# A change to a kernel

A Trainium2 kernel in raw Bass. Each change is traced through the code before it is run; then its result is given, and at the end why.

## The inputs

From the reference program:

~~~python
kernel_name = 'mk_adaln_ffn_d2_seqx_r8_ae1ce8'
~~~

The reference program's inputs, by name, type and shape:

~~~text
x: float32 [64, 32, 512]
cond_128: float32 [64, 128]
fside_S_0: float32 [32]
L0_cond_W0: float32 [128, 128]
L0_cond_b0: float32 [128]
L0_cond_W1: float32 [128, 128]
L0_cond_b1: float32 [128]
L0_cond_W2: float32 [128, 8]
L0_cond_b2: float32 [8]
L0_cond_weight: float32 [8, 32, 32, 1]
L0_cond_bias_k: float32 [8, 32]
L0_ffn_gate_q: int32 [1376, 512]
L0_ffn_gate_scale: float32 [1376]
L0_ffn_gate_A: float32 [512, 32]
L0_ffn_gate_B: float32 [32, 1376]
L0_ffn_up_q: int32 [1376, 512]
L0_ffn_up_scale: float32 [1376]
L0_ffn_up_A: float32 [512, 32]
L0_ffn_up_B: float32 [32, 1376]
L0_ffn_down_q: int32 [512, 1376]
L0_ffn_down_scale: float32 [512]
L0_ffn_down_A: float32 [1376, 32]
L0_ffn_down_B: float32 [32, 512]
L1_cond_weight: float32 [32, 8, 9]
L1_cond_c_weight: float32 [32, 128]
L1_ffn_weight: float32 [512, 512]
~~~

## The kernel

This version passes the check below. Parts that the changes do not touch are left out, as marked.

~~~python
from contextlib import ExitStack
import concourse.bass as bass
from concourse import mybir
F32 = mybir.dt.float32
F32R = mybir.dt.float32r
BF16 = mybir.dt.bfloat16
I32 = mybir.dt.int32
U16 = mybir.dt.uint16
ACT = mybir.ActivationFunctionType
ALU = mybir.AluOpType
AX_X = mybir.AxisListType.X
P = 128
B, S, H = 64, 32, 512
TOKENS = B * S
I = 1376
R = 32
EXPERTS = 8
TAPS, PAD = 9, 4
CONV_GROUPS = 4
Q_ZERO, Q_STEP, LR_SCALE = 7.5, 0.005, 0.02
FP8_MAX, AMAX_MIN = 448.0, 1e-12
HC = H // P
IC = -(-I // P)
GROUPS = TOKENS // P
GB = P // S
TILE = 512
TILES = TOKENS // TILE
TG = TILE // P
PAIRS = B // 2
CG = S // CONV_GROUPS
RING = 8
STACKED = 3
# ... lines 33 to 41 stand in the diff
        def sb(name, shape, dt, stack=ctx):
            return stack.enter_context(nc.sbuf_tensor(name, shape, dt))
        def sem(name):
            return ctx.enter_context(nc.semaphore(name))
        ps = ctx.enter_context(nc.psum_tensor("ps", [P, 8, 512], F32))
        x_nat = sb("x_nat", [P, GROUPS, H], F32)
        conv_wt = sb("conv_wt", [P, TAPS, P], F32R)
        ctx_bias = sb("ctx_bias", [P, PAIRS], F32)
        ident = sb("ident", [P, P], F32)
        ones = sb("ones", [P, P], F32)
# ... lines 52 to 57 left out
        gate_b4 = sb("gate_b4", [P, I], F32R)
        up_b4 = sb("up_b4", [P, I], F32R)
        down_b4 = sb("down_b4", [P, H], F32R)
# ... lines 61 to 64 left out
        mix = sb("mix", [P, GROUPS, P], F32)
# ... lines 66 to 69 left out
        up_sc = sb("up_sc", [P, IC], F32)
        t_part = sb("t_part", [P, 2, R], F32)
        t_rep = sb("t_rep", [P, 2, 4, R], F32)
        t4d = sb("t4d", [P, 2, P], F32R)
        phase1 = ExitStack()
        gate_w = sb("gate_w", [P, HC * I], F32R, phase1)
        up_w = sb("up_w", [P, HC * I], F32R, phase1)
        h_hi = sb("h_hi", [P, IC, TILE], F32R, phase1)
        h_lo = sb("h_lo", [P, IC, TILE], F32R, phase1)
# ... lines 79 to 91 stand in the diff
        probs = sb("probs", [B, EXPERTS], F32, early)
        att = sb("att", [B, EXPERTS], F32, early)
# ... lines 94 to 100 stand in the diff
        stage_gate_b = sb("stage_gate_b", [P, I], F32, early)
        stage_up_b = sb("stage_up_b", [P, I], F32, early)
        stage_down_b = sb("stage_down_b", [P, H], F32, early)
        stage_down_a = sb("stage_down_a", [P, IC, R], F32, early)
        stage_conv = sb("stage_conv", [P, TAPS, CG], F32, early)
        stage_mask = sb("stage_mask", [P, 2 * CONV_GROUPS], F32, early)
# ... lines 107 to 112 stand in the diff
        conv_part = sb("conv_part", [64, 2, H], F32, phase2)
        z_buf = sb("z_buf", [P, 2, H], F32, phase2)
        ffn_f = sb("ffn_f", [P, HC * H], F32, phase2)
        ffn_q = sb("ffn_q", [P, HC * H], BF16, phase2)
        v16 = sb("v16", [P, 2, H], BF16, phase2)
        e16 = sb("e16", [P, 2, H], BF16, phase2)
        m16 = sb("m16", [P, 2, H], BF16, phase2)
        v_plus = sb("v_plus", [P, 2, H], F32, phase2)
        q_raw = sb("q_raw", [P, 2, H], BF16, phase2)
# ... lines 122 to 124 left out
        cond_in = sem("cond_in")
        mixw_in = sem("mixw_in")
        x_in = [sem(f"x_in{t}") for t in range(TILES)]
        lr_in = sem("lr_in")
        lrb_in = sem("lrb_in")
# ... lines 130 to 135 left out
        const_set = sem("const_set")
        mix_zero = sem("mix_zero")
        h0_mm, h0_act = sem("h0_mm"), sem("h0_act")
        h1_mm, h1_act = sem("h1_mm"), sem("h1_act")
        logit_mm = sem("logit_mm")
        soft = sem("soft")
        exp_done = sem("exp_done")
        att_tr = sem("att_tr")
        att_ready = sem("att_ready")
        mix_mm = sem("mix_mm")
        mix_ready = sem("mix_ready")
        aggb_mm, aggb_ready = sem("aggb_mm"), sem("aggb_ready")
# ... lines 148 to 151 left out
        lrb_hi, lrb_ready = sem("lrb_hi"), sem("lrb_ready")
        down_hi, down_ready = sem("down_hi"), sem("down_ready")
# ... lines 154 to 157 left out
        p_mm, p_hi_ready, p_lo_ready = sem("p_mm"), sem("p_hi_ready"), sem("p_lo_ready")
# ... lines 159 to 162 left out
        silu_ready, h_ready = sem("silu_ready"), sem("h_ready")
        h_hi_ready, h_lo_ready = sem("h_hi_ready"), sem("h_lo_ready")
        down_mm = sem("down_mm")
        part_ready, rep_ready, rep_tr = sem("part_ready"), sem("rep_ready"), sem("rep_tr")
# ... lines 167 to 173 stand in the diff
        wmax, wmax_tr, wsc_mm = sem("wmax"), sem("wmax_tr"), sem("wsc_mm")
        xmax, xmax_tr, xsc_mm = sem("xmax"), sem("xmax_tr"), sem("xsc_mm")
        scales_ready = sem("scales_ready")
        v_ready, exp_ready, m_ready = sem("v_ready"), sem("exp_ready"), sem("m_ready")
# ... lines 178 to 181 left out
        slots = [("gate", ic) if m == 0 else ("up", ic) for ic in range(IC) for m in range(2)]
# ... lines 183 to 192 left out
        def slot_weights(n):
            kind, ic = slots[n]
            w = {"gate": gate_w[:], "up": up_w[:], "down": down_w[:].rearrange("p c n -> p (c n)")}[kind]
            return w[:, H * ic:H * ic + slot_width(n)]
        def bank(ic, n):
            return 4 * (ic % 2) + n
        split_buf = [a_buf[:, 1, :], b_buf[:, 1, :], a_buf[:, 0, :], b_buf[:, 0, :]]
        p_hi, p_lo = h_hi[:, IC - 2, :], h_lo[:, IC - 2, :]
        t4 = [h_hi[:, IC - 1, :], h_lo[:, IC - 1, :]]
        def plain(ap):
# ... lines 203 to 219 stand in the diff
                    sp.wait_ge(q_ready, n - RING + 1)
                sp.dma_start(slot(n), slot_dram(n)).then_inc(q_in[n % RING], 16)
            for n in range(4):
# ... lines 223 to 230 stand in the diff
            sp.dma_start(stage_down_a[:].rearrange("p c r -> p (c r)"), down_a).then_inc(down_in, 16)
            sp.dma_start(stage_down_b[:], down_b).then_inc(down_in, 16)
            sp.dma_start(stage_conv[:].rearrange("p t o -> p (t o)"), conv_w).then_inc(conv_in, 16)
            sp.dma_start(stage_mask[:], block_mask).then_inc(conv_in, 16)
            sp.dma_start(stage_side[:], fside).then_inc(conv_in, 16)
            sp.dma_start(stage_ctx_w[:], ctx_w).then_inc(conv_in, 16)
            for n in range(RING, 2 * IC):
                load_slot(n)
            sp.dma_start(x_nat[:, TG:2 * TG, :], x_tile(x, 1)).then_inc(x_in[1], 16)
            for n in range(2 * IC, 3 * IC):
                load_slot(n)
            sp.wait_ge(q_ready, 3 * IC)
            for t in range(2, TILES):
                sp.dma_start(x_nat[:, t * TG:(t + 1) * TG, :], x_tile(x, t)).then_inc(x_in[t], 16)
            sp.wait_ge(down_mm, TILES * TG)
            sp.dma_start(ffn_f[:], ffn_w).then_inc(ffn_in, 16)
            for g in range(GROUPS):
                sp.wait_ge(o_ready, g + 1)
                sp.dma_start(out[g * P:(g + 1) * P, :], o_buf[:, g % 4, :]).then_inc(out_done[g % 4], 16)
            for n in range(4):
                sp.wait_ge(out_done[n], 16 * GROUPS // 4)
# ... lines 252 to 272 stand in the diff
                    for g in range(t * TG, (t + 1) * TG):
                        last = mm(ps[:, c, (g % TG) * P:(g % TG + 1) * P], x_nat[:, g, c * P:(c + 1) * P],
                                  mix[:, g, :], start=True, stop=True)
                    last.then_inc(cond_mm, 1)
                    yield
            def down_low_rank_turn(t, j):
                n = t * TG + j
                pe.wait_ge(rep_ready, n + 1)
                nc.tensor.transpose(ps[:, 6 + j % 2, P:2 * P], t_rep[:, j % 2].rearrange("p m r -> p (m r)"),
                                    ident[:]).then_inc(rep_tr, 1)
            def down_low_rank(t, j):
                n = t * TG + j
                pe.wait_ge(t4d_hi_ready, n + 1)
                pe.wait_ge(t4d_lo_ready, n + 1)
                mm(ps[:, 6 + j % 2, :], t4d[:, j % 2, :], down_b4[:], start=True, stop=True).then_inc(down_l_mm, 1)
            def down(t, j):
                if j == 0:
                    pe.wait_ge(u_ready, t * IC + IC - 1)
                    if t == 0:
                        pe.wait_ge(down_ready, 1)
                if j >= 2:
                    pe.wait_ge(y_ready, t * TG + j - 1)
                for ic in range(IC):
                    k = width(ic)
                    if j == 0:
                        pe.wait_ge(h_lo_ready, t * IC + ic + 1)
                        if t == 0:
                            pe.wait_ge(q_ready, 2 * IC + ic + 1)
# ... lines 301 to 304 left out
                    for part in (h_hi, h_lo):
# ... lines 306 to 308 left out
                        last = mm(ps[:, 6 + j % 2, 0:2 * R], lhs,
                                  down_a_w[0:k, ic].rearrange("p m r -> p (m r)"), start=first, stop=end)
                last.then_inc(down_mm, 1)
            def quantised(t, ic, m):
# ... lines 313 to 316 left out
                for c in range(HC):
                    for part in (x1_hi, x1_lo):
                        last = mm(ps[0:k, bank(ic, 2 * m), :], w[:, H * ic + c * k:H * ic + (c + 1) * k],
                                  part[:, c, :], start=c == 0 and part is x1_hi, stop=c == HC - 1 and part is x1_lo)
                last.then_inc(q_mm, 1)
            def low_rank(t, ic, m):
# ... lines 323 to 340 stand in the diff
            last.then_inc(ctx_mm, 1)
            pe.wait_ge(aggb_ready, TILES)
            pe.wait_ge(ctx_ready, 1)
            for t in range(TILES):
                if t == 0:
                    pe.wait_ge(lra_ready, 1)
                pe.wait_ge(x1_hi_ready, (t + 1) * HC)
                pe.wait_ge(x1_lo_ready, (t + 1) * HC)
                for c in range(HC):
                    for part in (x1_hi, x1_lo):
                        last = mm(ps[:, bank(0, 1), :], lr_a_w[:, c].rearrange("p m v r -> p (m v r)"),
                                  part[:, c, :], start=c == 0 and part is x1_hi,
                                  stop=c == HC - 1 and part is x1_lo)
                last.then_inc(p_mm, 1)
# ... lines 355 to 357 left out
                if t > 0:
                    down_low_rank(t - 1, TG - 1)
                quantised(t, 0, 1)
                pe.wait_ge(p_hi_ready, t + 1)
                pe.wait_ge(p_lo_ready, t + 1)
                if t > 0:
                    pe.wait_ge(y_ready, t * TG)
                for m in range(2):
                    mm(ps[:, bank(1, 2 * m + 1), :], sel[:, m, :], p_hi, start=True, stop=False)
                    mm(ps[:, bank(1, 2 * m + 1), :], sel[:, m, :], p_lo, start=False, stop=True).then_inc(sel_mm, 1)
# ... lines 368 to 374 stand in the diff
                    low_rank(t, 0, m)
                low_rank(t, 1, 0)
                low_rank(t, 1, 1)
                for ic in range(2, IC):
                    pe.wait_ge(u_ready, t * IC + ic - 1)
# ... lines 380 to 382 left out
                down(t, 0)
                down(t, 1)
                down(t, 2)
                if t + 1 < TILES:
# ... lines 387 to 394 stand in the diff
                if g >= 2:
                    pe.wait_ge(tt_ready, g - 1)
                for c in range(HC):
                    last = nc.tensor.transpose(ps[:, 4 + g % 2, c * P:(c + 1) * P],
                                               z_buf[:, g % 2, c * P:(c + 1) * P], ident[:])
                last.then_inc(z_tr, 1)
            def spread_scale(maxima, tr_sem, row_sem, mm_sem, col, row):
# ... lines 402 to 404 left out
                mm(ps[:, 7, 0:2], ones[0:1, :], small[0:1, row:row + 2], start=True, stop=True).then_inc(mm_sem, 1)
            for p in range(PAIRS):
                pe.wait_ge(stack_hi_ready, p + 1)
                pe.wait_ge(stack_lo_ready, p + 1)
                if p >= 4:
                    pe.wait_ge(z_ready, p - 3)
                for k in range(TAPS):
# ... lines 412 to 417 stand in the diff
                    spread_scale(wmax, wmax_tr, wmax, wsc_mm, GROUPS, 0)
            turn(GROUPS - 1)
            spread_scale(xmax, xmax_tr, xmax, xsc_mm, GROUPS + 1, 8)
            pe.wait_ge(ffn_ready, HC)
            for g in range(GROUPS):
# ... lines 423 to 425 left out
                for c in range(HC):
                    last = mm(ps[:, g % 4, :], q_fp8[:, g % 2, c * P:(c + 1) * P], ffn_q[:, c * H:(c + 1) * H],
                              start=c == 0, stop=c == HC - 1)
                last.then_inc(ffn_mm, 1)
# ... lines 430 to 465 stand in the diff
            def h_high(t, ic):
                n = t * IC + ic
# ... lines 468 to 476 stand in the diff
                    act.wait_ge(scale_ready, 2)
                for ic in range(IC):
                    n = t * IC + ic
                    k = width(ic)
# ... lines 481 to 483 left out
                    activation(a_buf[0:k, ic % 2, :], ps[0:k, bank(ic, 0), :], copy,
                               scale=gate_sc[0:k, ic:ic + 1]).then_inc(ag_ready, 1)
                    act.wait_ge(q_mm, 2 * n + 2)
                    activation(b_buf[0:k, ic % 2, :], ps[0:k, bank(ic, 2), :], copy,
                               scale=up_sc[0:k, ic:ic + 1]).then_inc(au_ready, 1)
                    if ic == 0:
                        for m in range(2):
                            act.wait_ge(sel_mm, 2 * t + m + 1)
                            activation(t4[m], ps[:, bank(1, 2 * m + 1), :], copy).then_inc(t4_hi_ready, 1)
# ... lines 493 to 496 left out
                h_high(t, IC - 1)
                for j in range(TG):
                    down_part(t, j)
                    if j == 2 and t + 1 < TILES:
# ... lines 501 to 524 stand in the diff
                activation(conv_part[:, p % 2, :], ps[64:P, p % 4, :], ACT.Identity,
                           bias=ctx_bias[64:P, p:p + 1]).then_inc(part_out, 1)
                if p % 2 == 1 and p >= 3:
                    keep_turned(p // 2 - 1)
            keep_turned(GROUPS - 1)
            act.wait_ge(scales_ready, 3)
            for g in range(GROUPS):
                if g >= 2:
                    act.wait_ge(exp_ready, g - 1)
                activation(v16[:, g % 2, :].rearrange("p (c q) -> p c q", c=HC), t_t[:, :, g * P:(g + 1) * P], copy,
                           scale=small[:, 16:17]).then_inc(v_ready, 1)
# ... lines 536 to 541 stand in the diff
                    k = width(ic)
                    pool.wait_ge(h_hi_ready, n + 1)
                    nc.gpsimd.tensor_tensor(h_lo[0:k, ic, :], a_buf[0:k, ic % 2, :], plain(h_hi[0:k, ic, :]),
                                            ALU.subtract).then_inc(h_lo_ready, 1)
                    if ic == 1 and t > 0:
                        n = t * TG - 1
                        pool.wait_ge(y_ready, n + 1)
                        nc.gpsimd.tensor_tensor(x_nat[:, n, :], y_buf[:, n % 2, :], x_nat[:, n, :],
                                                ALU.add).then_inc(x2_ready, 1)
                for j in range(TG - 1 if t + 1 < TILES else TG):
                    n = t * TG + j
                    pool.wait_ge(y_ready, n + 1)
                    nc.gpsimd.tensor_tensor(x_nat[:, n, :], y_buf[:, j % 2, :], x_nat[:, n, :],
                                            ALU.add).then_inc(x2_ready, 1)
            for g in range(GROUPS):
                pool.wait_ge(v_plus_ready, g + 1)
                if g >= 2:
                    pool.wait_ge(q_fp8_ready, g - 1)
                nc.gpsimd.tensor_tensor(q_raw[:, g % 2, :], v_plus[:, g % 2, :], m16[:, g % 2, :],
                                        ALU.subtract).then_inc(q_raw_ready, 1)
        @block.vector
# ... lines 563 to 571 stand in the diff
            v.reciprocal(stat[:, 2:3], stat[:, 1:2]).then_inc(soft, 1)
            dve.wait_ge(soft, 3)
            v.tensor_scalar(att[:], probs[:], stat[:, 2:3], None, ALU.mult).then_inc(soft, 1)
            dve.wait_ge(att_tr, 1)
# ... lines 576 to 590 stand in the diff
            def split_mixed(t):
                for c in range(HC):
                    dve.wait_ge(cond_mm, t * HC + c + 1)
                    v.tensor_tensor(split_buf[c], ps[:, c, :], agg_b[:, t * TILE:(t + 1) * TILE],
                                    ALU.add).then_inc(xs_ready, 1)
                    if c > 0:
                        split_low(t, c - 1)
                split_low(t, HC - 1)
            def split_low(t, c):
                dve.wait_ge(x1_hi_ready, t * HC + c + 1)
                v.tensor_tensor(x1_lo[:, c, :], split_buf[c], plain(x1_hi[:, c, :]),
                                ALU.subtract).then_inc(x1_lo_ready, 1)
            dve.wait_ge(lra_hi, 1)
            v.tensor_tensor(lr_a_w[:, :, :, 1, :], stage_lr_a[:], plain(lr_a_w[:, :, :, 0, :]),
                            ALU.subtract).then_inc(lra_ready, 1)
# ... lines 606 to 608 left out
            split_mixed(0)
            dve.wait_ge(scale_in, 2 * 16)
            v.tensor_scalar(gate_sc[:], gate_sc[:], Q_STEP, None, ALU.mult).then_inc(scale_ready, 1)
            v.tensor_scalar(up_sc[:], up_sc[:], Q_STEP, None, ALU.mult).then_inc(scale_ready, 1)
# ... lines 613 to 633 stand in the diff
            v.tensor_tensor(full.rearrange("p (t n o) -> p t n o", t=TAPS, o=CG),
                            stage_conv[:].unsqueeze(2).to_broadcast([P, TAPS, 2 * CONV_GROUPS, CG]),
                            stage_mask[:].unsqueeze(1).unsqueeze(3).to_broadcast([P, TAPS, 2 * CONV_GROUPS, CG]),
                            ALU.mult).then_inc(conv_full, 1)
            dve.wait_ge(conv_hi, 1)
            v.tensor_tensor(conv_wt[:, :, 64:P], full.rearrange("p (t o) -> p t o", t=TAPS),
                            plain(conv_wt[:, :, 0:64]), ALU.subtract).then_inc(conv_ready, 1)
# ... lines 641 to 648 stand in the diff
                    dve.wait_ge(x2_ready, n - 1)
                v.tensor_tensor(y_buf[:, j % 2, :], ps[:, 4 + j % 2, :], down_sb[:], ALU.mult).then_inc(yq_ready, 1)
            def down_t4(t, j):
                dve.wait_ge(t4d_hi_ready, t * TG + j + 1)
                v.tensor_tensor(t4d[64:P, j % 2, :], ps[64:P, 6 + j % 2, P:2 * P], plain(t4d[64:P, j % 2, :]),
                                ALU.subtract).then_inc(t4d_lo_ready, 1)
            def down_sum(t, j):
                n = t * TG + j
                dve.wait_ge(down_l_mm, n + 1)
# ... lines 658 to 668 stand in the diff
                    dve.wait_ge(t4_hi_ready, 2 * t + m + 1)
                    v.tensor_tensor(t4[m][64:P], ps[64:P, bank(1, 2 * m + 1), :], plain(t4[m][64:P]),
                                    ALU.subtract).then_inc(t4_lo_ready, 1)
                for ic in range(IC):
                    n = t * IC + ic
                    k = width(ic)
                    a, b = a_buf[0:k, ic % 2, :], b_buf[0:k, ic % 2, :]
                    if t == 0:
                        for later in range(2 * ic + 4, min(2 * ic + 6, 2 * IC)):
# ... lines 678 to 683 left out
                    v.tensor_tensor(a, ps[0:k, bank(ic, 1), :], a, ALU.add).then_inc(g_ready, 1)
                    dve.wait_ge(au_ready, n + 1)
                    dve.wait_ge(l_mm, 2 * n + 2)
                    v.tensor_tensor(b, ps[0:k, bank(ic, 3), :], b, ALU.add).then_inc(u_ready, 1)
                    dve.wait_ge(silu_ready, n + 1)
                    dve.wait_ge(u_ready, n + 1)
                    v.tensor_tensor(a, a, b, ALU.mult).then_inc(h_ready, 1)
                if t == 0:
                    for later in range(2 * IC + 4, 3 * IC):
                        convert(later)
                for j in range(TG):
                    down_rep(t, j)
                    down_scaled(t, j)
                    if j < TG - 1:
                        if j == 2 and t + 1 < TILES:
# ... lines 699 to 717 stand in the diff
                v.tensor_reduce(largest, ps[0:1, 6, 0:P], AX_X, ALU.max).then_inc(maxima, 1)
                dve.wait_ge(maxima, 2)
                v.tensor_scalar(largest, largest, AMAX_MIN, None, ALU.max).then_inc(maxima, 1)
                dve.wait_ge(maxima, 3)
                v.reciprocal(small[0:1, row:row + 1], largest).then_inc(maxima, 1)
                v.tensor_scalar(small[0:1, row + 1:row + 2], largest, 1.0 / FP8_MAX, None,
                                ALU.mult).then_inc(maxima, 1)
            weight_steps = [0]
            def step(ins):
# ... lines 727 to 743 stand in the diff
                                    apply_absolute_value=True).then_inc(amax_ready, 1)
                if p == 2:
                    dve.wait_ge(ffn_in, 16)
                    v.tensor_reduce(amax[:, GROUPS:GROUPS + 1], ffn_f[:], AX_X, ALU.max,
# ... lines 748 to 750 left out
                if p == 6:
                    dve.wait_ge(wsc_mm, 1)
                    v.tensor_scalar(small[:, 18:19], ps[:, 7, 0:1], FP8_MAX, None, ALU.mult).then_inc(scales_ready, 1)
# ... lines 754 to 768 left out
            dve.wait_ge(amax_ready, GROUPS)
            v.tensor_reduce(amax[:, GROUPS + 1:GROUPS + 2], amax[:, 0:GROUPS], AX_X, ALU.max).then_inc(xmax, 1)
            scale_from(xmax, xmax_tr, 8)
            dve.wait_ge(xsc_mm, 1)
            v.tensor_scalar(small[:, 16:17], ps[:, 7, 0:1], FP8_MAX, None, ALU.mult).then_inc(scales_ready, 1)
            v.tensor_scalar(small[:, 17:18], ps[:, 7, 1:2], small[:, 19:20], None, ALU.mult).then_inc(scales_ready, 1)
# ... lines 775 to 781 left out
            def output(g):
# ... lines 783 to 785 left out
                v.scalar_tensor_tensor(o_buf[:, g % 4, :], ps[:, g % 4, :], small[:, 17:18], x_nat[:, g, :],
                                       ALU.mult, ALU.add).then_inc(o_ready, 1)
            for g in range(GROUPS):
# ... lines 789 to 795 left out
                v.tensor_scalar(m, e, E4M3_MIN_NORMAL, ROUND_AT_3_BITS, ALU.max, ALU.mult).then_inc(m_ready, 1)
                dve.wait_ge(m_ready, g + 1)
                v.scalar_tensor_tensor(v_plus[:, g % 2, :].rearrange("p (c q) -> p c q", c=HC),
                                       t_t[:, :, g * P:(g + 1) * P], small[:, 16:17],
                                       m.rearrange("p (c q) -> p c q", c=HC), ALU.mult,
                                       ALU.add).then_inc(v_plus_ready, 1)
# ... lines 802 to 808 left out
def kernel(x, cond_128, fside_S_0, L0_cond_W0, L0_cond_b0, L0_cond_W1, L0_cond_b1, L0_cond_W2, L0_cond_b2,
# ... lines 810 to 815 left out
    a = np.asarray
    def chunked(w):
        w = a(w).T.reshape(HC, P, I)
        return np.concatenate([w[:, :, ic * P:ic * P + width(ic)].transpose(1, 0, 2).reshape(P, -1)
                               for ic in range(IC)], axis=1)
    def by_chunk(w):
        w = a(w)
        w = np.concatenate([w, np.zeros((IC * P - I,) + w.shape[1:], w.dtype)])
        return w.reshape(IC, P, -1).transpose(1, 0, 2).reshape(P, -1)
# ... lines 825 to 840 stand in the diff
        "up_b": np.tile(a(L0_ffn_up_B), (4, 1)),
        "down_q": by_chunk(a(L0_ffn_down_q).T), "down_s": broadcast(L0_ffn_down_scale, P),
        "down_a": by_chunk(L0_ffn_down_A), "down_b": np.tile(a(L0_ffn_down_B), (4, 1)),
        "conv_w": np.tile(conv_w, (4, 1)), "ctx_w": a(L1_cond_c_weight).T,
        "fside": np.tile(a(fside_S_0), 4)[:, None],
        "ffn_w": a(L1_ffn_weight).reshape(HC, P, H).transpose(1, 0, 2).reshape(P, -1),
        "block_mask": block_mask, "ident": np.eye(P, dtype=np.float32), "sel": sel,
    }
    arrays = {f"in_{k}": np.ascontiguousarray(v) for k, v in arrays.items()}
# ... lines 850 to 856 left out
~~~

## The check

Each version is built for the chip and then run in the instruction-level simulator with its race detector on. The run must end, and the outputs must be finite and agree with the reference within bounds. A version can fail by a data race, a semaphore race, a deadlock, NaN or inf, wrong values, a read of memory that it has not written, or a refusal by the build. The simulator fills memory that was never written with NaN and refuses most reads of bytes that still belong to an earlier tile.

## Change 1, to the kernel above

~~~diff
--- before.py
+++ after.py
@@ -33,9 +33,13 @@
 EXP_MASK = 0x7F80
 E4M3_MIN_NORMAL = 2.0 ** -6
 ROUND_AT_3_BITS = 1.5 * 2.0 ** 20
+COND_WIDTHS = (B, P, P, EXPERTS, 1, 1, EXPERTS)
+COND_AT = tuple(sum(COND_WIDTHS[:n]) for n in range(len(COND_WIDTHS)))
+COND_COLS = sum(COND_WIDTHS)
+OB = P // S
 def width(ic):
     return min(P, I - ic * P)
-def build(nc, x, cond_t, w0, b0, w1, b1, w2, b2, cond_w, bias_k, gate_q, up_q, gate_s, up_s,
+def build(nc, x, cond_pack, cond_w, bias_k, gate_q, up_q, gate_s, up_s,
           lr_a, gate_b, up_b, down_q, down_s, down_a, down_b, conv_w, ctx_w, fside, ffn_w,
           block_mask, ident_in, sel_in, out):
     with ExitStack() as ctx:
@@ -79,13 +83,7 @@
         phase1.close()
         early = ExitStack()
         pad_gate = sb("pad_gate", [P, 2 * HC * I], F32, early)
-        w0_sb = sb("w0_sb", [P, P], F32, early)
-        w1_sb = sb("w1_sb", [P, P], F32, early)
-        w2_sb = sb("w2_sb", [P, EXPERTS], F32, early)
-        cond_sb = sb("cond_sb", [P, B], F32, early)
-        b0_sb = sb("b0_sb", [P, 1], F32, early)
-        b1_sb = sb("b1_sb", [P, 1], F32, early)
-        b2_sb = sb("b2_sb", [B, EXPERTS], F32, early)
+        cond_in_sb = sb("cond_in_sb", [P, COND_COLS], F32, early)
         h0 = sb("h0", [P, B], F32, early)
         h1 = sb("h1", [P, B], F32, early)
         logits = sb("logits", [B, EXPERTS], F32, early)
@@ -94,7 +92,7 @@
         att_t = sb("att_t", [EXPERTS, B], F32, early)
         stat = sb("stat", [B, 4], F32, early)
         bias_k_sb = sb("bias_k_sb", [EXPERTS, S], F32, early)
-        cond_w_sb = sb("cond_w_sb", [EXPERTS, S, P], F32, early)
+        cond_w_sb = sb("cond_w_sb", [EXPERTS, S // OB, P], F32, early)
         att_bias = sb("att_bias", [EXPERTS, B, S], F32, early)
         stage_lr_a = sb("stage_lr_a", [P, HC, 2, R], F32, early)
         stage_sel = sb("stage_sel", [P, 2, P], F32, early)
@@ -107,6 +105,9 @@
         stage_side = sb("stage_side", [P, 1], F32, early)
         stage_ctx_w = sb("stage_ctx_w", [P, S], F32, early)
         early.close()
+        cond_sb, w0_sb, w1_sb, w2_sb, b0_sb, b1_sb, b2_sb = (
+            cond_in_sb[0:rows, COND_AT[n]:COND_AT[n] + COND_WIDTHS[n]]
+            for n, rows in enumerate((P, P, P, P, P, P, B)))
         phase2 = ExitStack()
         t_t = sb("t_t", [P, HC, TOKENS], F32, phase2)
         stacked = [sb(f"stacked{n}", [P, H + 2 * PAD], F32R, phase2) for n in range(STACKED)]
@@ -167,7 +168,6 @@
         t4d_hi_ready, t4d_lo_ready = sem("t4d_hi_ready"), sem("t4d_lo_ready")
         down_l_mm = sem("down_l_mm")
         yq_ready, y_ready, x2_ready = sem("yq_ready"), sem("y_ready"), sem("x2_ready")
-        pads_set = sem("pads_set")
         stack_hi_ready, stack_lo_ready = sem("stack_hi_ready"), sem("stack_lo_ready")
         conv_mm, part_out, z_ready = sem("conv_mm"), sem("part_out"), sem("z_ready")
         z_tr, tt_ready, amax_ready = sem("z_tr"), sem("tt_ready"), sem("amax_ready")
@@ -203,17 +203,23 @@
             return ap.bitcast(F32)
         def x_tile(dram, t):
             return dram[t * TILE:(t + 1) * TILE, :].rearrange("(g p) h -> p g h", p=P)
+        def spread_mix(copy, b, args):
+            for q in range(OB):
+                src = ps[q * S:(q + 1) * S, 5, :].rearrange("p (o g b) -> p b g o", g=GROUPS, b=GB)[:, b]
+                dst = mix[b * S:(b + 1) * S, :, b * S:(b + 1) * S].rearrange("p g (o q) -> p q g o", q=OB)[:, q]
+                last = copy(dst, src, *args)
+            return last
         block = ctx.enter_context(nc.Block())
         @block.sync
         def _(sp):
-            for dst, src in ((cond_sb, cond_t), (w0_sb, w0), (b0_sb, b0), (w1_sb, w1), (b1_sb, b1),
-                             (w2_sb, w2), (b2_sb, b2)):
-                sp.dma_start(dst[:], src).then_inc(cond_in, 16)
+            sp.dma_start(cond_in_sb[:], cond_pack).then_inc(cond_in, 16)
             sp.dma_start(cond_w_sb[:].rearrange("k o p -> k (o p)"), cond_w).then_inc(mixw_in, 16)
             sp.dma_start(bias_k_sb[:], bias_k).then_inc(mixw_in, 16)
             sp.dma_start(ident[:], ident_in).then_inc(lr_in, 16)
             sp.dma_start(stage_sel[:].rearrange("p m q -> p (m q)"), sel_in).then_inc(lr_in, 16)
             sp.dma_start(stage_lr_a[:].rearrange("p c m r -> p (c m r)"), lr_a).then_inc(lr_in, 16)
+            sp.dma_start(stage_gate_b[:], gate_b).then_inc(lrb_in, 16)
+            sp.dma_start(stage_up_b[:], up_b).then_inc(lrb_in, 16)
             sp.dma_start(x_nat[:, 0:TG, :], x_tile(x, 0)).then_inc(x_in[0], 16)
             def load_slot(n):
                 if n >= RING:
@@ -223,8 +229,6 @@
                 load_slot(n)
             sp.dma_start(gate_sc[:], gate_s).then_inc(scale_in, 16)
             sp.dma_start(up_sc[:], up_s).then_inc(scale_in, 16)
-            sp.dma_start(stage_gate_b[:], gate_b).then_inc(lrb_in, 16)
-            sp.dma_start(stage_up_b[:], up_b).then_inc(lrb_in, 16)
             for n in range(4, RING):
                 load_slot(n)
             sp.dma_start(down_sb[:], down_s).then_inc(down_in, 16)
@@ -252,21 +256,27 @@
         @block.tensor
         def _(pe):
             mm = nc.tensor.matmul
-            pe.wait_ge(cond_in, 7 * 16)
-            mm(ps[:, 0, 0:B], w0_sb[:], cond_sb[:], start=True, stop=True).then_inc(h0_mm, 1)
+            pe.wait_ge(cond_in, 16)
+            mm(ps[:, 0, 0:B], w0_sb, cond_sb, start=True, stop=True).then_inc(h0_mm, 1)
             pe.wait_ge(h0_act, 1)
-            mm(ps[:, 1, 0:B], w1_sb[:], h0[:], start=True, stop=True).then_inc(h1_mm, 1)
+            mm(ps[:, 1, 0:B], w1_sb, h0[:], start=True, stop=True).then_inc(h1_mm, 1)
             pe.wait_ge(h1_act, 1)
-            mm(ps[0:B, 2, 0:EXPERTS], h1[:], w2_sb[:], start=True, stop=True).then_inc(logit_mm, 1)
+            mm(ps[0:B, 2, 0:EXPERTS], h1[:], w2_sb, start=True, stop=True).then_inc(logit_mm, 1)
             pe.wait_ge(soft, 4)
             pe.wait_ge(lr_in, 3 * 16)
             nc.tensor.transpose(ps[0:EXPERTS, 3, 0:B], att[:], ident[0:B, 0:B]).then_inc(att_tr, 1)
             pe.wait_ge(att_ready, 1)
             pe.wait_ge(mixw_in, 2 * 16)
-            for o in range(S):
-                last = mm(ps[:, 4 + o // 8, (o % 8) * B:(o % 8 + 1) * B], cond_w_sb[:, o, :], att_t[:],
-                          start=True, stop=True)
+            for o in range(S // OB):
+                last = mm(ps[:, 5, o * B:(o + 1) * B], cond_w_sb[:, o, :], att_t[:], start=True, stop=True)
             last.then_inc(mix_mm, 1)
+            def mixed_bias(t):
+                mm(ps[:, 4 + t, :], ones[0:EXPERTS, :],
+                   att_bias[:].rearrange("k b s -> k (b s)")[:, t * TILE:(t + 1) * TILE],
+                   start=True, stop=True).then_inc(aggb_mm, 1)
+            pe.wait_ge(const_set, 1)
+            pe.wait_ge(att_ready, 2)
+            mixed_bias(0)
             def condition(t):
                 pe.wait_ge(x_in[t], 16)
                 for c in range(HC):
@@ -323,18 +333,15 @@
                 w = (gate_b4, up_b4)[m]
                 mm(ps[0:width(ic), bank(ic, 2 * m + 1), :], w[:, ic * P:ic * P + width(ic)], t4[m],
                    start=True, stop=True).then_inc(l_mm, 1)
-            pe.wait_ge(mix_ready, 1)
+            pe.wait_ge(mix_ready, 2)
             for _ in condition(0):
                 pass
-            pe.wait_ge(att_ready, 2)
-            pe.wait_ge(const_set, 1)
-            for t in range(TILES):
-                mm(ps[:, 4 + t, :], ones[0:EXPERTS, :],
-                   att_bias[:].rearrange("k b s -> k (b s)")[:, t * TILE:(t + 1) * TILE],
-                   start=True, stop=True).then_inc(aggb_mm, 1)
+            pe.wait_ge(att_ready, 3)
+            for t in range(1, TILES):
+                mixed_bias(t)
             pe.wait_ge(conv_in, 4 * 16)
             pe.wait_ge(aggb_ready, 1)
-            pair_cond = cond_sb[:].rearrange("p (n m) -> p n m", m=2)
+            pair_cond = cond_sb.rearrange("p (n m) -> p n m", m=2)
             for q in range(4):
                 last = mm(ps[q * S:(q + 1) * S, 4, 0:PAIRS], stage_ctx_w[:], pair_cond[:, :, q % 2],
                           start=True, stop=True)
@@ -368,7 +375,7 @@
                 quantised(t, 1, 0)
                 quantised(t, 1, 1)
                 if t == 0:
-                    pe.wait_ge(lrb_ready, 1)
+                    pe.wait_ge(lrb_ready, 2)
                 for m in range(2):
                     pe.wait_ge(t4_hi_ready, 2 * t + m + 1)
                     pe.wait_ge(t4_lo_ready, 2 * t + m + 1)
@@ -387,8 +394,6 @@
                     for _ in condition(t + 1):
                         pass
                 down(t, 3)
-            down_low_rank_turn(TILES - 1, TG - 1)
-            down_low_rank(TILES - 1, TG - 1)
             pe.wait_ge(conv_ready, 1)
             def turn(g):
                 pe.wait_ge(z_ready, 2 * g + 2)
@@ -412,6 +417,10 @@
                     last = mm(ps[:, p % 4, :], conv_wt[:, k, :], stacked[p % STACKED][:, k:k + H],
                               start=k == 0, stop=k == TAPS - 1)
                 last.then_inc(conv_mm, 1)
+                if p == 0:
+                    down_low_rank_turn(TILES - 1, TG - 1)
+                if p == 1:
+                    down_low_rank(TILES - 1, TG - 1)
                 if p % 2 == 0 and p >= 2:
                     turn(p // 2 - 1)
                 if p == 4:
@@ -430,36 +439,45 @@
         @block.scalar
         def _(act):
             copy, activation = ACT.Copy, nc.scalar.activation
-            act.wait_ge(cond_in, 7 * 16)
+            act.wait_ge(cond_in, 16)
             act.wait_ge(h0_mm, 1)
-            activation(h0[:], ps[:, 0, 0:B], ACT.Gelu, bias=b0_sb[:]).then_inc(h0_act, 1)
+            activation(h0[:], ps[:, 0, 0:B], ACT.Gelu, bias=b0_sb).then_inc(h0_act, 1)
             act.wait_ge(h1_mm, 1)
-            activation(h1[:], ps[:, 1, 0:B], ACT.Gelu, bias=b1_sb[:]).then_inc(h1_act, 1)
+            activation(h1[:], ps[:, 1, 0:B], ACT.Gelu, bias=b1_sb).then_inc(h1_act, 1)
             act.wait_ge(soft, 2)
             activation(probs[:], logits[:], ACT.Exp, bias=stat[:, 0:1], accum_out=stat[:, 1:2]).then_inc(exp_done, 1)
             act.wait_ge(lr_in, 3 * 16)
             activation(sel[:], stage_sel[:], copy)
             activation(lr_a_w[:, :, :, 0, :], stage_lr_a[:], copy).then_inc(lra_hi, 1)
+            act.wait_ge(mix_mm, 1)
+            act.wait_ge(mix_zero, 1)
+            for b in range(2, GB):
+                last = spread_mix(activation, b, (copy,))
+            last.then_inc(mix_ready, 1)
             def split_mixed(t):
                 for c in range(HC):
                     act.wait_ge(xs_ready, t * HC + c + 1)
                     activation(x1_hi[:, c, :], split_buf[c], copy).then_inc(x1_hi_ready, 1)
-            for t in range(TILES):
+            def keep_bias(t):
                 act.wait_ge(aggb_mm, t + 1)
                 activation(agg_b[:, t * TILE:(t + 1) * TILE], ps[:, 4 + t, :], copy).then_inc(aggb_ready, 1)
+            keep_bias(0)
+            act.wait_ge(lrb_in, 2 * 16)
+            activation(gate_b4[:], stage_gate_b[:], copy).then_inc(lrb_hi, 1)
+            activation(up_b4[:], stage_up_b[:], copy).then_inc(lrb_hi, 1)
             split_mixed(0)
-            act.wait_ge(lrb_in, 2 * 16)
-            activation(gate_b4[:], stage_gate_b[:], copy, scale=LR_SCALE).then_inc(lrb_hi, 1)
-            activation(up_b4[:], stage_up_b[:], copy, scale=LR_SCALE).then_inc(lrb_hi, 1)
+            for t in range(1, TILES):
+                keep_bias(t)
             act.wait_ge(down_in, 3 * 16)
             activation(down_a_w[:, :, 0, :], stage_down_a[:], copy).then_inc(down_hi, 1)
-            activation(down_b4[:], stage_down_b[:], copy, scale=LR_SCALE).then_inc(down_hi, 1)
+            activation(down_b4[:], stage_down_b[:], copy).then_inc(down_hi, 1)
             act.wait_ge(conv_full, 1)
             activation(conv_wt[:, :, 0:64], y_buf[:].rearrange("p a b -> p (a b)")[:, 0:TAPS * 64]
                        .rearrange("p (t o) -> p t o", t=TAPS), copy).then_inc(conv_hi, 1)
             def down_part(t, j):
                 act.wait_ge(down_mm, t * TG + j + 1)
-                activation(t_part[:, j % 2, :], ps[:, 6 + j % 2, R:2 * R], copy).then_inc(part_ready, 1)
+                activation(t_part[:, j % 2, :], ps[:, 6 + j % 2, R:2 * R], copy,
+                           scale=LR_SCALE).then_inc(part_ready, 1)
             def down_t4(t, j):
                 act.wait_ge(rep_tr, t * TG + j + 1)
                 activation(t4d[:, j % 2, :], ps[:, 6 + j % 2, P:2 * P], copy).then_inc(t4d_hi_ready, 1)
@@ -468,9 +486,16 @@
                 act.wait_ge(h_ready, n + 1)
                 k = width(ic)
                 activation(h_hi[0:k, ic, :], a_buf[0:k, ic % 2, :], copy).then_inc(h_hi_ready, 1)
+            def stack_high(p):
+                r0, g = 64 * (p % 2), p // 2
+                act.wait_ge(x2_ready, g + 1)
+                if p >= STACKED:
+                    act.wait_ge(conv_mm, p - STACKED + 1)
+                activation(stacked[p % STACKED][r0:r0 + 64, PAD:PAD + H], x_nat[r0:r0 + 64, g, :],
+                           copy).then_inc(stack_hi_ready, 1)
             for t in range(TILES):
                 act.wait_ge(p_mm, t + 1)
-                activation(p_hi, ps[:, bank(0, 1), :], copy).then_inc(p_hi_ready, 1)
+                activation(p_hi, ps[:, bank(0, 1), :], copy, scale=LR_SCALE).then_inc(p_hi_ready, 1)
                 if t > 0:
                     down_t4(t - 1, TG - 1)
                 if t == 0:
@@ -501,24 +526,18 @@
                         split_mixed(t + 1)
                     if j < TG - 1:
                         down_t4(t, j)
-            down_t4(TILES - 1, TG - 1)
-            act.wait_ge(pads_set, 1)
-            def stack_high(p):
-                r0, g = 64 * (p % 2), p // 2
-                act.wait_ge(x2_ready, g + 1)
-                if p >= STACKED:
-                    act.wait_ge(conv_mm, p - STACKED + 1)
-                activation(stacked[p % STACKED][r0:r0 + 64, PAD:PAD + H], x_nat[r0:r0 + 64, g, :],
-                           copy).then_inc(stack_hi_ready, 1)
+                    if t == TILES - 1 and j == 0:
+                        for p in range(STACKED):
+                            stack_high(p)
             def keep_turned(g):
                 act.wait_ge(z_tr, g + 1)
                 activation(t_t[:, :, g * P:(g + 1) * P], ps[:, 4 + g % 2, :].rearrange("p (c q) -> p c q", c=HC),
                            copy).then_inc(tt_ready, 1)
-            stack_high(0)
-            stack_high(1)
             for p in range(PAIRS):
-                if p + 2 < PAIRS:
-                    stack_high(p + 2)
+                if 1 <= p < PAIRS - STACKED + 1:
+                    stack_high(p + STACKED - 1)
+                if p == 1:
+                    down_t4(TILES - 1, TG - 1)
                 act.wait_ge(conv_mm, p + 1)
                 if p >= 2:
                     act.wait_ge(z_ready, p - 1)
@@ -536,6 +555,12 @@
         @block.gpsimd
         def _(pool):
             nc.gpsimd.memset(mix[:], 0.0).then_inc(mix_zero, 1)
+            for m, (w, st) in enumerate(((gate_b4, stage_gate_b), (up_b4, stage_up_b))):
+                pool.wait_ge(lrb_hi, m + 1)
+                for q in (1, 3):
+                    rows = slice(q * S, (q + 1) * S)
+                    last = nc.gpsimd.tensor_tensor(w[rows, :], st[rows, :], plain(w[rows, :]), ALU.subtract)
+                last.then_inc(lrb_ready, 1)
             for t in range(TILES):
                 for ic in range(IC):
                     n = t * IC + ic
@@ -563,9 +588,9 @@
         def _(dve):
             v = nc.vector
             v.memset(ones[:], 1.0).then_inc(const_set, 1)
-            dve.wait_ge(cond_in, 7 * 16)
+            dve.wait_ge(cond_in, 16)
             dve.wait_ge(logit_mm, 1)
-            v.tensor_tensor(logits[:], ps[0:B, 2, 0:EXPERTS], b2_sb[:], ALU.add).then_inc(soft, 1)
+            v.tensor_tensor(logits[:], ps[0:B, 2, 0:EXPERTS], b2_sb, ALU.add).then_inc(soft, 1)
             dve.wait_ge(soft, 1)
             v.tensor_reduce(stat[:, 0:1], logits[:], AX_X, ALU.max, negate=True).then_inc(soft, 1)
             dve.wait_ge(exp_done, 1)
@@ -576,15 +601,17 @@
             v.tensor_copy(att_t[:], ps[0:EXPERTS, 3, 0:B]).then_inc(att_ready, 1)
             dve.wait_ge(att_ready, 1)
             dve.wait_ge(mixw_in, 2 * 16)
-            v.tensor_tensor(att_bias[:], att_t[:].unsqueeze(2).to_broadcast([EXPERTS, B, S]),
-                            bias_k_sb[:].unsqueeze(1).to_broadcast([EXPERTS, B, S]), ALU.mult).then_inc(att_ready, 1)
+            def expert_bias(b0, b1):
+                v.tensor_tensor(att_bias[:, b0:b1], att_t[:, b0:b1].unsqueeze(2).to_broadcast([EXPERTS, b1 - b0, S]),
+                                bias_k_sb[:].unsqueeze(1).to_broadcast([EXPERTS, b1 - b0, S]),
+                                ALU.mult).then_inc(att_ready, 1)
+            expert_bias(0, TILE // S)
             dve.wait_ge(mix_mm, 1)
             dve.wait_ge(mix_zero, 1)
-            for b in range(GB):
-                rows = slice(b * S, (b + 1) * S)
-                src = ps[rows, 4:8, :].rearrange("p k (o g b) -> p g (k o) b", o=8, b=GB)[:, :, :, b]
-                last = v.tensor_copy(mix[rows, :, b * S:(b + 1) * S], src)
+            for b in range(2):
+                last = spread_mix(v.tensor_copy, b, ())
             last.then_inc(mix_ready, 1)
+            expert_bias(TILE // S, B)
             def convert(n):
                 dve.wait_ge(q_in[n % RING], 16 * (n // RING + 1))
                 v.tensor_scalar(slot_weights(n), slot(n), Q_ZERO, None, ALU.subtract).then_inc(q_ready, 1)
@@ -613,21 +640,13 @@
             dve.wait_ge(conv_in, 4 * 16)
             dve.wait_ge(ctx_mm, 1)
             v.tensor_scalar(ctx_bias[:], ps[:, 4, 0:PAIRS], stage_side[:], None, ALU.add).then_inc(ctx_ready, 1)
-            for m, (w, st) in enumerate(((gate_b4, stage_gate_b), (up_b4, stage_up_b))):
-                dve.wait_ge(lrb_hi, m + 1)
-                for q in (1, 3):
-                    rows = slice(q * S, (q + 1) * S)
-                    last = v.scalar_tensor_tensor(w[rows, :], st[rows, :], LR_SCALE, plain(w[rows, :]),
-                                                  ALU.mult, ALU.subtract)
-            last.then_inc(lrb_ready, 1)
             convert(2)
             convert(3)
             dve.wait_ge(down_hi, 2)
             v.tensor_tensor(down_a_w[:, :, 1, :], stage_down_a[:], plain(down_a_w[:, :, 0, :]), ALU.subtract)
             for q in (1, 3):
                 rows = slice(q * S, (q + 1) * S)
-                v.scalar_tensor_tensor(down_b4[rows, :], stage_down_b[rows, :], LR_SCALE, plain(down_b4[rows, :]),
-                                       ALU.mult, ALU.subtract)
+                v.tensor_tensor(down_b4[rows, :], stage_down_b[rows, :], plain(down_b4[rows, :]), ALU.subtract)
             dve.wait_ge(down_in, 3 * 16)
             v.tensor_scalar(down_sb[:], down_sb[:], Q_STEP, None, ALU.mult).then_inc(down_ready, 1)
             full = y_buf[:].rearrange("p a b -> p (a b)")[:, 0:TAPS * 64]
@@ -641,8 +660,9 @@
             def down_rep(t, j):
                 n = t * TG + j
                 dve.wait_ge(part_ready, n + 1)
-                v.tensor_tensor(t_rep[:, j % 2], ps[:, 6 + j % 2, 0:R].unsqueeze(1).to_broadcast([P, 4, R]),
-                                t_part[:, j % 2].unsqueeze(1).to_broadcast([P, 4, R]), ALU.add).then_inc(rep_ready, 1)
+                v.scalar_tensor_tensor(t_rep[:, j % 2], ps[:, 6 + j % 2, 0:R].unsqueeze(1).to_broadcast([P, 4, R]),
+                                       LR_SCALE, t_part[:, j % 2].unsqueeze(1).to_broadcast([P, 4, R]),
+                                       ALU.mult, ALU.add).then_inc(rep_ready, 1)
             def down_scaled(t, j):
                 n = t * TG + j
                 if n >= 2:
@@ -658,11 +678,18 @@
                 dve.wait_ge(yq_ready, n + 1)
                 v.tensor_tensor(y_buf[:, j % 2, :], ps[:, 6 + j % 2, :], y_buf[:, j % 2, :],
                                 ALU.add).then_inc(y_ready, 1)
+            def stack_low(p):
+                r0, g = 64 * (p % 2), p // 2
+                dve.wait_ge(stack_hi_ready, p + 1)
+                s = stacked[p % STACKED]
+                v.tensor_tensor(s[64 - r0:P - r0, PAD:PAD + H], x_nat[r0:r0 + 64, g, :],
+                                plain(s[r0:r0 + 64, PAD:PAD + H]), ALU.subtract).then_inc(stack_lo_ready, 1)
             for t in range(TILES):
                 if t > 0:
                     down_t4(t - 1, TG - 1)
                 dve.wait_ge(p_hi_ready, t + 1)
-                v.tensor_tensor(p_lo, ps[:, bank(0, 1), :], plain(p_hi), ALU.subtract).then_inc(p_lo_ready, 1)
+                v.scalar_tensor_tensor(p_lo, ps[:, bank(0, 1), :], LR_SCALE, plain(p_hi), ALU.mult,
+                                       ALU.subtract).then_inc(p_lo_ready, 1)
                 if t > 0:
                     down_sum(t - 1, TG - 1)
                 for m in range(2):
@@ -699,19 +726,12 @@
                             split_mixed(t + 1)
                         down_t4(t, j)
                         down_sum(t, j)
-            down_t4(TILES - 1, TG - 1)
-            dve.wait_ge(down_mm, TILES * TG)
-            for s in stacked:
-                v.memset(plain(s[:, 0:PAD]), 0.0)
-                last = v.memset(plain(s[:, PAD + H:]), 0.0)
-            last.then_inc(pads_set, 1)
-            down_sum(TILES - 1, TG - 1)
-            def stack_low(p):
-                r0, g = 64 * (p % 2), p // 2
-                dve.wait_ge(stack_hi_ready, p + 1)
-                s = stacked[p % STACKED]
-                v.tensor_tensor(s[64 - r0:P - r0, PAD:PAD + H], x_nat[r0:r0 + 64, g, :],
-                                plain(s[r0:r0 + 64, PAD:PAD + H]), ALU.subtract).then_inc(stack_lo_ready, 1)
+                    if t == TILES - 1 and j == 0:
+                        for s in stacked:
+                            v.memset(plain(s[:, 0:PAD]), 0.0)
+                            v.memset(plain(s[:, PAD + H:]), 0.0)
+                        for p in range(STACKED):
+                            stack_low(p)
             def scale_from(maxima, tr_sem, row):
                 dve.wait_ge(tr_sem, 1)
                 largest = small[0:1, row + 2:row + 3]
@@ -727,17 +747,19 @@
                 ins.then_inc(wq_step, 1)
                 weight_steps[0] += 1
                 dve.wait_ge(wq_step, weight_steps[0])
-            stack_low(0)
-            stack_low(1)
             for p in range(PAIRS):
-                if p + 2 < PAIRS:
-                    stack_low(p + 2)
+                if 1 <= p < PAIRS - STACKED + 1:
+                    stack_low(p + STACKED - 1)
+                if p == 1:
+                    down_t4(TILES - 1, TG - 1)
                 r0, g = 64 * (p % 2), p // 2
                 dve.wait_ge(part_out, p + 1)
                 if g >= 2 and p % 2 == 0:
                     dve.wait_ge(z_tr, g - 1)
                 v.tensor_tensor(z_buf[r0:r0 + 64, g % 2, :], ps[0:64, p % 4, :], conv_part[:, p % 2, :],
                                 ALU.add).then_inc(z_ready, 1)
+                if p == 1:
+                    down_sum(TILES - 1, TG - 1)
                 if p % 2 == 1:
                     dve.wait_ge(z_ready, p + 1)
                     v.tensor_reduce(amax[:, g:g + 1], z_buf[:, g % 2, :], AX_X, ALU.max,
@@ -825,16 +847,18 @@
     def broadcast(w, n):
         return np.broadcast_to(a(w)[None, :], (n, len(w)))
     lr_a = np.stack([a(L0_ffn_gate_A), a(L0_ffn_up_A)], axis=1).reshape(HC, P, 2 * R).transpose(1, 0, 2)
-    cond_w = np.tile(a(L0_cond_weight)[..., 0], (1, 1, GB)).reshape(EXPERTS, S * P)
+    cond_pack = np.zeros((P, COND_COLS), np.float32)
+    for at, w in zip(COND_AT, (a(cond_128).T, a(L0_cond_W0), a(L0_cond_W1), a(L0_cond_W2), a(L0_cond_b0)[:, None],
+                               a(L0_cond_b1)[:, None], broadcast(L0_cond_b2, B))):
+        cond_pack[:w.shape[0], at:at + w.shape[1]] = w
     conv_w = a(L1_cond_weight).reshape(CONV_GROUPS, CG, CG, TAPS).transpose(0, 2, 3, 1).reshape(S, TAPS * CG)
     row, col = np.arange(P)[:, None], np.arange(2 * CONV_GROUPS)[None, :]
     block_mask = ((row // S % 2 == col // CONV_GROUPS) & (row % S // CG == col % CONV_GROUPS)).astype(np.float32)
     row, col = np.arange(P)[:, None], np.arange(2 * P)[None, :]
     sel = ((row % R == col % R) & (row // (2 * R) == col // P)).astype(np.float32)
     arrays = {
-        "x": a(x).reshape(TOKENS, H), "cond_t": a(cond_128).T, "w0": a(L0_cond_W0), "b0": a(L0_cond_b0)[:, None],
-        "w1": a(L0_cond_W1), "b1": a(L0_cond_b1)[:, None], "w2": a(L0_cond_W2), "b2": broadcast(L0_cond_b2, B),
-        "cond_w": cond_w, "bias_k": a(L0_cond_bias_k),
+        "x": a(x).reshape(TOKENS, H), "cond_pack": cond_pack,
+        "cond_w": a(L0_cond_weight).reshape(EXPERTS, S * S), "bias_k": a(L0_cond_bias_k),
         "gate_q": chunked(L0_ffn_gate_q), "up_q": chunked(L0_ffn_up_q),
         "gate_s": by_chunk(L0_ffn_gate_scale), "up_s": by_chunk(L0_ffn_up_scale),
         "lr_a": lr_a.reshape(P, -1), "gate_b": np.tile(a(L0_ffn_gate_B), (4, 1)),
~~~

### Trace

1. The diff, in order:
   - COND_* constants and OB=4 are added, and the `build` signature takes `cond_pack`.
   - Seven condition tiles become `cond_in_sb` [128, 338]; `cond_w_sb` shrinks from [8,32,128] to [8,8,128]; named slices follow.
   - `pads_set` is removed, and `spread_mix` reads PSUM bank 5.
   - Sync: one condition DMA; `stage_gate_b` and `stage_up_b` load earlier.
   - PE: 8 mix matmuls into bank 5, `mixed_bias(0)` early in bank 4, `mix_ready` 2, `att_ready` 3, `lrb_ready` 2, and the last low-rank step moved into conv p=0 and p=1.
   - ACT: half of the mix copies, `keep_bias` split up, LR_SCALE moved to `p_hi` and `t_part`, `stack_high` at t=3, j=0.
   - Pool: the low halves of `gate_b4` and `up_b4`.
   - DVE: `expert_bias` in two pieces, the other half of the mix copies, scaling in `p_lo` and `down_rep`, earlier pads and `stack_low`.
   - Host: `cond_pack`, untiled `cond_w`.

2. Condition pack. The widths 64,128,128,8,1,1,8 give offsets 0,64,192,320,328,329,330 and 338 columns. The host's order is cond.T, W0, W1, W2, b0, b1, b2, and the names have the same order. The host array is zero-filled, so the DMA writes all 128 rows. One DMA gives 16, which PE, ACT and DVE wait for. Closed.

3. Mix layout. Flat `cond_w` column out*32+in becomes chunk o, row q*32+in, with out = 4*o+q. The output for chunk 7 takes columns 448..511 of bank 5, so it fits. `spread_mix` splits 512 as o=8, g=16, b=4 and writes column 4*o+q. For b=1, q=3, o=7 that is output 31 of batch 4g+1, placed at rows 32..63. The values are right. `mix_ready` reaches 2 from one DVE and one ACT increment, and both engines waited for `mix_zero`.

4. Banks in the same place. Can ACT and DVE read bank 5 together? DVE runs b=0,1 and ACT runs b=2,3. Each loops q=0..3 over quadrants 0..3 of `ps[..., 5, :]`, after the same `mix_mm` >= 1 and `mix_zero` >= 1. No wait stands between the two sets. The Trainium skill's page on PSUM counts a ScalarE read against a VectorE read in one bank and quadrant as a collision. This is an unordered pair on the chip; whether the detector counts read against read is not shown.

5. Early bias. `mixed_bias(0)` writes bank 4 after `const_set` and `att_ready` 2, which covers b 0..15, or 512 columns of `att_bias`. The later bias matmuls write banks 5..7 only after `mix_ready` 2 and `att_ready` 3. The context matmul in bank 4 waits `aggb_ready` 1. Closed.

6. Scaling. `p_hi` and `p_lo` now carry LR_SCALE, and `gate_b4` and `up_b4` do not. `t_part` carries it, `down_rep` scales its PSUM part, and `down_b4` does not. The product has the factor once on each path.

7. Earlier stacking. Relative to the start of phase1, `t_t` takes 0..32768 and the three `stacked` tiles take 32768..39008. That lies in `up_w` (22016..44032). At t=3, j=0, ACT has waited `down_mm` 13 and DVE `down_l_mm` 13, which come after the last `quantised` of gate and up on PE. The pads are written before `stack_low` on DVE, whose increment PE awaits, so `pads_set` is covered. Conv then stacks p+2 for p=1..29, which is 3..31. Closed.

8. Moved tail. PE p=0 needs `rep_ready` 16 from DVE's j=3. ACT p=1 waits `rep_tr` 16 before `conv_mm` 2; DVE p=1 makes `t4d_lo_ready` 16. PE issues conv 1 first and then `down_low_rank`. DVE takes `part_out` 2, then `down_sum`. Pool's x2 16 is first needed by stack 30, at p=28. No cycle. Bank 7 is next written after `wmax`, which follows `down_sum` on DVE.

9. Aliasing of the early tiles, since `cond_w_sb` lost 12288 bytes per partition and everything after it moved down. Phase1 holds `gate_w` 0..22016, `up_w` ..44032, `h_hi` ..66560, `h_lo` ..89088. Early reuses the base:
   - `pad_gate` 0..44032, `cond_in_sb` ..45384, h0 and h1 ..45896, logits, probs and att ..45992.
   - `att_t` ..46248, `stat` ..46264, `bias_k_sb` ..46392, `cond_w_sb` ..50488, `att_bias` ..58680.
   - `stage_lr_a` ..59704, `stage_sel` ..60728, `stage_gate_b` 60728..66232, `stage_up_b` 66232..71736.

   Padding of the small tiles moves these by tens of bytes only.

10. Who writes there first? `p_hi` is `h_hi[:, IC - 2, :]`, slot 9: 44032+9*2048 = 62464..64512. It lies wholly inside `stage_gate_b`. `t4[0]`, slot 10, is 64512..66560 and crosses the end of `stage_gate_b` and the start of `stage_up_b`. Before the change `stage_gate_b` stood at 73016..78520, clear of both.

11. Is Pool's read of `stage_gate_b` ordered before ACT's `p_hi` write at t=0? Pool waits `lrb_hi` 1 and reads `st[rows, :]` for rows 32..63 and 96..127, all 1376 columns. Its only signal is `last.then_inc(lrb_ready, 1)`. ACT writes `p_hi` after `act.wait_ge(p_mm, t + 1)`. PE's `p_mm` rests on `aggb_ready`, `ctx_ready`, `lra_ready`, `x1_hi_ready` and `x1_lo_ready`, all from ACT or DVE. DVE's old wait and subtraction for this pair are gone. PE's `lrb_ready` 2 stands after `p_mm`, the selection matmuls and `quantised(t, 1, 1)`. So no printed chain orders Pool's read before ACT's write, on partitions that both touch. The same holds for `t4[0]` against Pool's reads of both stages: ACT waits `sel_mm`, which PE issues before its `lrb_ready` wait.

12. Could ACT's own program order close it? ACT issued `lrb_hi` before, which orders Pool's start and not its finish. The question ends as a write-after-read race.

13. Weighing. Layout, scaling and semaphore counts hold, and no deadlock is found. The moved stage tiles put `p_hi` and `t4[0]` over bytes that Pool reads with nothing to order them, on every schedule as far as happens-before goes. The unordered reads of bank 5 point to the same class. A data race is expected.

Verdict before the run: it fails with a data race (chance of passing: 5 in 100).

### Result

The version failed with a data race.

~~~text
PsumBankConflict: PSUM bank conflict (core 0): DVE READ(ps) and the earlier Activation READ(ps) both use PSUM bank 5, partitions 0-31, and nothing orders them: the earlier instruction is Activation instruction #6 and engine DVE is only synchronized with Activation instructions through #3.
Prior Instruction I-2652 : ACT Activation wait:S[mix_zero]>=1 out=[dt.float32@mix_set+131136:[[2048, 32], [128, 16], [4, 8]]] in=[dt.float32@ps_set+2562:[[4096, 32], [4, 16], [64, 8]], 0, 1, 0] func=ActivationFunctionType.Copy 
Current Instruction I-3629 : DVE TensorCopy wait:S[mix_zero]>=1 out=[dt.float32@mix_set:[[2048, 32], [128, 16], [4, 8]]] in=[dt.float32@ps_set+2560:[[4096, 32], [4, 16], [64, 8]]] 
~~~

## Trying a fix

Step 4 found it: I-3629 (DVE, `ps_set+2560`, b=0) and I-2652 (Activation, `ps_set+2562`, b=2) read bank 5, partitions 0-31, unordered. Separate banks restore independence. Steps 10 to 12 name a hidden race, Pool's stage reads against `p_hi`; ACT must await `lrb_ready` 2.

~~~diff
--- before.py
+++ after.py
@@ -206,5 +206,5 @@
         def spread_mix(copy, b, args):
             for q in range(OB):
-                src = ps[q * S:(q + 1) * S, 5, :].rearrange("p (o g b) -> p b g o", g=GROUPS, b=GB)[:, b]
+                src = ps[q * S:(q + 1) * S, 5 + b // 2, :].rearrange("p (o g b) -> p b g o", g=GROUPS, b=GB)[:, b]
                 dst = mix[b * S:(b + 1) * S, :, b * S:(b + 1) * S].rearrange("p g (o q) -> p q g o", q=OB)[:, q]
                 last = copy(dst, src, *args)
@@ -269,5 +269,6 @@
             pe.wait_ge(mixw_in, 2 * 16)
             for o in range(S // OB):
-                last = mm(ps[:, 5, o * B:(o + 1) * B], cond_w_sb[:, o, :], att_t[:], start=True, stop=True)
+                for k in range(2):
+                    last = mm(ps[:, 5 + k, o * B:(o + 1) * B], cond_w_sb[:, o, :], att_t[:], start=True, stop=True)
             last.then_inc(mix_mm, 1)
             def mixed_bias(t):
@@ -495,4 +496,6 @@
                            copy).then_inc(stack_hi_ready, 1)
             for t in range(TILES):
+                if t == 0:
+                    act.wait_ge(lrb_ready, 2)
                 act.wait_ge(p_mm, t + 1)
                 activation(p_hi, ps[:, bank(0, 1), :], copy, scale=LR_SCALE).then_inc(p_hi_ready, 1)
~~~

DVE now reads only bank 5 and ACT only bank 6, both after `mix_mm`, and the later bias matmuls into both banks wait for `mix_ready` 2. Pool needs only the two `lrb_hi` increments that ACT issues earlier, so the added wait closes no cycle and covers `p_hi` and `t4`. What remains is a fault in left-out lines, such as a DVE wait for all of `aggb_ready` before `split_mixed(0)`. Chance of passing: 77 in 100.

The patched version passed the check.

The run confirms that the check accepts separate banks; it was not a chip run. The patch cures the named conflict and keeps both engines copying without mutual order. It costs bank 6 and eight more matmuls, and ACT's first `p_hi` now waits for Pool. The `lrb_ready` wait was not tested alone, so the staging race stays unproven. The forecast's DVE wait for all of `aggb_ready` was a guess at left-out lines; the pass excludes that deadlock.

## Why change 1 failed

The deciding rule is in the message and in the Trainium skill's page on PSUM. ScalarE and VectorE reads of one bank and quadrant at the same time raise a collision and mostly return wrong data, while different banks or different quadrants run clean. Before the change DVE alone made the mix copies, so queue order kept them apart. A chip would be harmed when the copies overlap; this kernel is not run there.

The trace in hindsight. The forecast was right. Step 4 decided it: it found the pair, the bank, the shared quadrants and the missing wait.

Its doubt, "whether the detector counts read against read is not shown", is settled: it does. Step 13 put the staging overlap first, but the message names bank 5.

The overlap of steps 9 to 12 is a likely second race that no run shows. Step 11 rests on the printed chains; some PE and DVE lines are left out. The patched version leaves the stage tiles where they are and orders Pool's reads before ACT's first `p_hi` by `lrb_ready` 2. ACT's later `t4` writes follow in its own program.

To carry over. When PSUM evacuation is divided between ScalarE and VectorE, list bank and 32-partition quadrant for each instruction, reads included, and divide by quadrant or bank unless a wait orders the engines. When an early staging tile shrinks, recompute which later buffers the following tiles overlap.
